# A change to a kernel

A Trainium2 kernel in raw Bass. Each change is traced through the code before it is run; then its result is given, and at the end why.

## The inputs

The reference program's inputs, by name, type and shape:

~~~text
L0_attn_hidden_states: float32 [1, 1024, 512]
L0_attn_W_in: float32 [2048, 512]
L0_attn_conv_w: float32 [1024, 4]
L0_attn_conv_b: float32 [1024]
L0_attn_Wx: float32 [64, 1024]
L0_attn_dt_ln_w: float32 [32]
L0_attn_b_ln_w: float32 [16]
L0_attn_c_ln_w: float32 [16]
L0_attn_Wdt: float32 [1024, 32]
L0_attn_dt_bias: float32 [1024]
L0_attn_A: float32 [1024, 16]
L0_attn_D_param: float32 [1024]
L0_attn_W_out: float32 [512, 1024]
L0_ffn_weight: float32 [512, 512]
L0_ffn_lora_A: float32 [8, 512, 16]
L0_ffn_lora_B: float32 [8, 16, 512]
L0_ffn_gw1: float32 [32, 512]
L0_ffn_gb1: float32 [32]
L0_ffn_ln_gamma: float32 [32]
L0_ffn_ln_beta: float32 [32]
L0_ffn_gw2: float32 [8, 32]
L0_ffn_gb2: float32 [8]
L0_c: float32 [1, 512]
L0_wmod: float32 [512, 3072]
~~~

## The kernel

This version passes the check below. Parts that the changes do not touch are left out, as marked.

~~~python
from contextlib import ExitStack
import concourse.bass as bass
from concourse import mybir
F32 = mybir.dt.float32
U32 = mybir.dt.uint32
ALU = mybir.AluOpType
ACT = mybir.ActivationFunctionType
AX_X = mybir.AxisListType.X
P = 128
T = 1024
H = 512
D = 1024
NS = 16
R = 32
KW = 4
NE, TOPK, ER, GH = 8, 2, 16, 32
# ... lines 17 to 19 left out
TC = 256
CHUNKS = T // TC
TT = TC // P
NT = T // P
KH = H // P
KD = D // P
PAIRS = KD // 2
UNITS = CHUNKS * NS
SLOTS = NS
SIDE = 4
N_DRIVE, N_DECAY, N_BREP = 3, 2, 2
NB = 2
XW = R + 2 * NS
CW, CB, DP, AC = 0, KD * KW, KD * KW + KD, KD * KW + 2 * KD
DCOLS = AC + NS * KD
# ... lines 35 to 54 stand in the diff
    return {n: (i % SIDE, i // SIDE + 1) for i, n in enumerate(names)}
def adaln_block(nc, x, w_in_u, w_in_g, dcols_d, w_x, w_dt, w_out, w_ffn, lora_a, lora_b, gw1, gw2,
                rows_d, c_d, w_mod, ident_d, iota_d, out):
    jobs = plan_jobs()
    b_scratch = nc.dram_tensor("b_scratch", (CHUNKS, NS, TC), F32, kind="Internal").ap()
    x2_scratch = nc.dram_tensor("x2_scratch", (T, H), F32, kind="Internal").ap()
    with ExitStack() as ctx:
# ... lines 62 to 65 left out
        wu = sb("wu", [P, KH, D])
        wg = sb("wg", [P, KH, D])
        wo = sb("wo", [P, KD, H])
# ... lines 69 to 71 left out
        wx = sb("wx", [P, KD, XW])
# ... lines 73 to 84 left out
        big = sb("big", [P, 6, KD * TC])
        wmod = big[:, :, :].rearrange("p a b -> p (a b)").rearrange("p (k n) -> p k n", k=KH)
        drive = [big[:, i, :].rearrange("p (d t) -> p d t", d=KD) for i in range(N_DRIVE)]
        acc = big[:, 3, :].rearrange("p (t d) -> p t d", t=TT)
        decay = [big[:, 4 + i, :].rearrange("p (d t) -> p d t", d=KD) for i in range(N_DECAY)]
# ... lines 90 to 93 left out
        xin = sb("xin", [P, TT, H])
        xn = sb("xn", [P, TT, H])
        hT = [sb(f"hT{i}", [P, KH, TC]) for i in range(2)]
        upre = [sb(f"upre{i}", [P, 2, KW - 1 + TC]) for i in range(2)]
        halo = sb("halo", [P, KD, KW - 1])
        xh = sb("xh", [P, KD, TC])
        u = [sb(f"u{i}", [P, KD, TC]) for i in range(2)]
        ssT = upre[0][0:XW, 0, 0:TC]
        bT = upre[1][0:R + NS, 0, 0:TC]
        ghT = upre[1][0:GH, 1, 0:TC]
# ... lines 104 to 108 left out
        delta = sb("delta", [P, KD, TC])
        du = sb("du", [P, KD, TC])
        brep = [sb(f"brep{i}", [P, NB, TC]) for i in range(N_BREP)]
        carry = sb("carry", [P, NS, KD])
        inj = [sb(f"inj{i}", [P, NS, KD]) for i in range(2)]
        stat = sb("stat", [P, TT, 6])
        mv = sb("mv", [P, TT, 2])
        rstd = sb("rstd", [P, TT, 1])
        mhalf = sb("mhalf", [P, 8])
        xres = sb("xres", [P, TT, H])
        gth = [sb(f"gth{i}", [P, 2, TC]) for i in range(2)]
        h2T = sb("h2T", [P, KH, TC])
        tmp = gth[0][:].rearrange("p i t -> p (i t)")
# ... lines 122 to 125 left out
        gh = sb("gh", [P, TT, GH])
# ... lines 127 to 139 left out
        stT = [ctx.enter_context(nc.psum_tensor(f"stT{i}", [P, KD * P], F32)) for i in range(2)]
        bank_ready = [sem(f"bank_ready{i}") for i in range(SIDE)]
        bank_free = [sem(f"bank_free{i}") for i in range(SIDE)]
        loads = ["c", "consts", "wm0", "wm1", "wm2", "wu", "wx", "wg", "wo", "wf", "small", "lora"]
        loaded = {n: sem(f"ld_{n}") for n in loads}
        n_load = {}
        xin_loaded, xres_loaded = sem("xin_loaded"), sem("xres_loaded")
# ... lines 147 to 153 left out
        var_ready, rstd_ready, xn_ready, xin_used = sem("var_ready"), sem("rstd_ready"), sem("xn_ready"), sem("xin_used")
        hT_ready, taps_ready, conv_done, halo_saved = sem("hT_ready"), sem("taps_ready"), sem("conv_done"), sem("halo_saved")
        tanh_ready, u_ready = sem("tanh_ready"), sem("u_ready")
        ssT_ready, ms_ready, rinv_ready, ssn_ready = sem("ssT_ready"), sem("ms_ready"), sem("rinv_ready"), sem("ssn_ready")
# ... lines 158 to 162 left out
        gth_ready, z_ready = sem("gth_ready"), sem("z_ready")
        x2_ready = sem("x2_ready")
        h2T_ready, x2m_ready = sem("h2T_ready"), sem("x2m_ready")
        gvar_ready, grstd_ready, gh_ready = sem("gvar_ready"), sem("grstd_ready"), sem("gh_ready")
# ... lines 167 to 169 left out
        def psum(name):
            return side[jobs[name][0]]
        def wait_job(eng, name):
            bank, nth = jobs[name]
            eng.wait_ge(bank_ready[bank], nth)
# ... lines 175 to 184 left out
            eng.wait_ge(loaded[name], 16 * n_load[name])
        def xn_front(c):
            return TT * (c + 1 + max(0, c - 2))
        def xn_back(c):
            return TT * (min(c + 3, CHUNKS) + c + 1)
        def slots():
# ... lines 191 to 200 stand in the diff
        block = ctx.enter_context(nc.Block())
        @block.sync
        def _(sp):
            def load(group, dst, src):
                n_load[group] = n_load.get(group, 0) + 1
                sp.dma_start(dst, src).then_inc(loaded[group], 16)
            load("c", ccol[:, 0, :], c_d)
            load("wm0", wmod[:, :, 0:1024], w_mod[:, :, 0:1024])
            xt = x.rearrange("(c t p) h -> c p t h", p=P, t=TT)
            sp.dma_start(xin[:], xt[0]).then_inc(xin_loaded, 16)
            load("consts", ident[:], ident_d)
            load("consts", iota[:], iota_d)
            load("consts", dcols[:], dcols_d)
            load("consts", rows[:], rows_d.broadcast_to([P, ROWS]))
            load("wu", wu[:], w_in_u)
            load("wx", wx[:], w_x)
            load("wx", wdt[:], w_dt)
# ... lines 218 to 231 stand in the diff
                if g % NB == 0 and 0 <= g < UNITS:
                    j = g // NB
                    if g % NS == 0:
                        sp.wait_ge(b_stored, 16 * (g // NS + 1))
                    if j >= N_BREP:
                        sp.wait_ge(drive_ready, NB * (j - N_BREP) + NB)
                    cc, n = g // NS, g % NS
                    src = b_scratch[cc:cc + 1, n:n + NB, :].broadcast_to([P, NB, TC])
                    sp.dma_start(brep[j % N_BREP][:], src).then_inc(brep_loaded[j % N_BREP], 16)
                if c == -1 and slot == 15:
                    load("wg", wg[:], w_in_g)
                    load("wo", wo[:], w_out)
                    load("wf", wf[:], w_ffn)
                    load("small", wg1[:], gw1)
# ... lines 246 to 252 stand in the diff
            sp.wait_ge(x2_stored, 16 * CHUNKS)
            sp.wait_ge(turned, TT * UNITS)
            sp.wait_ge(carried, UNITS - NS)
            sp.dma_start(x2r[:], x2_scratch.rearrange("(t p) h -> p t h", p=P)).then_inc(x2_back, 16)
            for t in range(NT):
                sp.wait_ge(fin_ready, t + 1)
                sp.dma_start(out[t * P:(t + 1) * P, :], fin[:, t % 4, :]).then_inc(out_stored[t % 4], 16)
            for i in range(4):
                sp.wait_ge(out_stored[i], 16 * NT // 4)
        @block.tensor
        def _(pe):
            def begin(name):
                bank, nth = jobs[name]
                if nth > 1:
                    pe.wait_ge(bank_free[bank], nth - 1)
                return side[bank]
            def end(name, ins):
                ins.then_inc(bank_ready[jobs[name][0]], 1)
            def mod_row(r):
                ps = begin(f"mod{r}")
                wait_load(pe, f"wm{r // 2}")
                for k in range(KH):
                    last = pe.matmul(ps[:, :], cbc[:, k, :], wmod[:, k, r * H:(r + 1) * H],
                                     start=(k == 0), stop=(k == KH - 1))
                end(f"mod{r}", last)
            def mod_cols(name, n_rows):
                ps = begin(name)
                pe.wait_ge(mrow_ready, n_rows)
                for i in range(2):
                    for k in range(KH):
                        last = pe.matmul(ps[:, i * KH + k:i * KH + k + 1], mrow[0:1, i, k * P:(k + 1) * P],
                                         ones[0:1, 0:1], start=True, stop=True)
                end(name, last)
            def turn_tokens(job, src):
                for j in range(2):
                    ps = begin(job(j))
                    for k in range(2):
                        for t in range(TT):
                            f = (2 * j + k) * P
                            last = pe.transpose(ps[:, k * TC + t * P:k * TC + (t + 1) * P],
                                                src[:, t, f:f + P], ident[:])
                    end(job(j), last)
            def project_pair(name, weights, q, rhs):
                ps = begin(name)
                for i in range(2):
                    d0 = (2 * q + i) * P
                    for k in range(KH):
# ... lines 300 to 333 stand in the diff
                        for i in range(2):
                            d0 = (2 * q + i) * P
# ... lines 336 to 343 stand in the diff
                        for i in range(2):
                            for t in range(TT):
                                d0 = (2 * q + i) * P
# ... lines 347 to 369 stand in the diff
                    wait_load(pe, "lora")
                    for t in range(TT):
                        for k in range(KH):
# ... lines 373 to 399 stand in the diff
                        last = pe.matmul(ps[:, t * NE:(t + 1) * NE], ghT[:, t * P:(t + 1) * P], wg2[:, :],
                                         start=True, stop=True)
                    end(f"gt.{c}", last)
            pe.wait_ge(consts_set, 1)
            wait_load(pe, "consts")
            pe.wait_ge(c_ready, 1)
            mod_row(SA)
            mod_row(CA)
            mod_cols("modA", 2)
# ... lines 409 to 418 stand in the diff
                    mod_cols("modB", 4)
                if 0 <= c < CHUNKS:
                    g = c * NS + slot
                    for t in range(TT):
                        k = TT * g + t
                        pe.wait_ge(scanned, g + 1)
                        if k >= 2:
                            pe.wait_ge(added, k - 1)
                        for d in range(KD):
                            last = pe.transpose(stT[k % 2][:, d * P:(d + 1) * P],
                                                drive[g % N_DRIVE][:, d, t * P:(t + 1) * P], ident[:])
                        last.then_inc(turned, 1)
            ps = begin("count")
            pe.wait_ge(hot_ready, 1)
            for t in range(NT):
                last = pe.matmul(ps[:, 0:TOPK * NE], ones[:], hot[:, t, :, :].rearrange("p k e -> p (k e)"),
                                 start=(t == 0), stop=(t == NT - 1))
            end("count", last)
            pe.wait_ge(lw_ready, 1)
            for j in range(2):
                ps = begin(f"lwT{j}")
                for i in range(NT // 2):
                    last = pe.transpose(ps[:, i * P:(i + 1) * P], lw[:, j * NT // 2 + i, :], ident[:])
                end(f"lwT{j}", last)
            for t in range(NT):
                ps = begin(f"lo{t}")
                pe.wait_ge(lwT_ready, t // (NT // 2) + 1)
                end(f"lo{t}", pe.matmul(ps[:, :], lwT[:, t, :], wlb[:, :], start=True, stop=True))
        @block.scalar
        def _(act):
            def evacuate_norm(job, dst, shift, ready):
                for j in range(2):
                    wait_job(act, job(j))
                    for i in range(2):
                        k = 2 * j + i
                        ins = act.activation(dst[:, k, :], psum(job(j))[:, i * TC:(i + 1) * TC], ACT.Identity,
                                             bias=mcol[:, shift, k:k + 1], scale=mcol[:, shift + 1, k:k + 1])
# ... lines 456 to 469 stand in the diff
                    wait_job(act, name)
                    if c >= 1 and q == 1:
                        act.wait_ge(b_stored, 16 * c)
                    if 4 * c + q >= 2:
                        act.wait_ge(conv_done, 4 * c + q - 1)
                        act.wait_ge(halo_saved, 4 * c + q - 1)
                    act.activation(upre[q % 2][:, :, KW - 1:], psum(name)[:, :].rearrange("p (i t) -> p i t", i=2),
                                   ACT.Copy).then_inc(taps_ready, 1)
                    for i in range(2):
                        d = 2 * q + i
                        ins = act.activation(xh[:, d, :], psum(name)[:, i * TC:(i + 1) * TC], ACT.Identity,
                                             bias=dcols[:, CB + d:CB + d + 1],
                                             scale=dcols[:, CW + d * KW + KW - 1:CW + d * KW + KW])
# ... lines 483 to 500 stand in the diff
                        act.wait_ge(b_stored, 16 * c)
                    act.activation(dtT[0:R, :], psum(name)[0:R, 0:TC], ACT.Copy).then_inc(dtT_ready, 1)
                    act.activation(bT[R:R + NS, :], psum(name)[R:R + NS, 0:TC], ACT.Copy).then_inc(bT_ready, 1)
# ... lines 504 to 510 stand in the diff
                        wait_job(act, f"dt{q}.{c}")
                        ins = act.activation(log[:, q * 512:(q + 1) * 512], psum(f"dt{q}.{c}")[:, :], ACT.Abs)
                        ins.then_inc(act_chain, 1)
                    act.wait_ge(act_chain, 5 * c + 4)
# ... lines 515 to 543 stand in the diff
                    act.sem_inc(free(f"ghT.{c}"), 1)
            wait_load(act, "c")
            act.activation(ccol[:, 1, :], ccol[:, 0, :], ACT.Tanh, scale=0.5).then_inc(c_tanh, 1)
            def mod_row_out(r, i, n):
                wait_job(act, f"mod{r}")
                act.activation(mrow[0:1, i, :], psum(f"mod{r}")[0:1, :], ACT.Copy,
                               ).then_inc(mrow_ready, 1)
                act.wait_ge(mrow_ready, n)
                act.sem_inc(free(f"mod{r}"), 1)
# ... lines 553 to 562 stand in the diff
                    mod_row_out(CBM, 1, 4)
                g = c * NS + slot + 2
                if 0 <= g < UNITS:
                    cc, n = g // NS, g % NS
                    if g == 0:
                        act.wait_ge(consts_set, 2)
                    if n == 0:
                        act.wait_ge(delta_ready, PAIRS * (cc + 1))
                    if g >= N_DECAY:
                        act.wait_ge(scanned, g - N_DECAY + 1)
                    for d in range(KD):
# ... lines 574 to 579 stand in the diff
            for j in range(2):
                wait_job(act, f"lwT{j}")
                half = NT // 2
                act.activation(lwT[:, j * half:(j + 1) * half, :].rearrange("p t n -> p (t n)"),
                               psum(f"lwT{j}")[:, :], ACT.Copy).then_inc(lwT_ready, 1)
                act.wait_ge(lwT_ready, j + 1)
                act.sem_inc(free(f"lwT{j}"), 1)
        @block.gpsimd
        def _(pool):
            chain = Chain(pool, pool_chain)
            pool.memset(mhalf[:], -0.5)
            chain(pool.memset(halo[:], 0.0))
# ... lines 592 to 617 stand in the diff
                    pool.wait_ge(u_ready, 2 * (c + 2))
                    pool.tensor_tensor(du[:], delta[:], u[(c + 1) % 2][:], ALU.mult).then_inc(du_ready, 1)
                g = c * NS + slot + 2
                if 0 <= g < UNITS:
                    j = g // NB
# ... lines 623 to 629 left out
                    pool.wait_ge(brep_loaded[j % N_BREP], 16 * (j // N_BREP + 1))
                    if g >= N_DRIVE:
                        pool.wait_ge(turned, TT * (g - N_DRIVE + 1))
                        if g - N_DRIVE < UNITS - NS:
                            pool.wait_ge(carried, g - N_DRIVE + 1)
# ... lines 635 to 640 stand in the diff
            state = {"var": 0}
            def norm_stats(src):
                for t in range(TT):
                    ins = dve.bn_stats(stat[:, t, :], src[:, t, :])
                chain(ins)
# ... lines 646 to 648 left out
                dve.tensor_scalar(rstd[:], mv[:, :, 1:2], LN_EPS, None, ALU.add).then_inc(var_ready, 1)
                state["var"] += 1
            def normalise(src):
                dve.wait_ge(rstd_ready, state["var"])
                for t in range(TT):
# ... lines 654 to 671 stand in the diff
                    for tap in range(KW - 1):
                        for i in range(2):
                            d = 2 * q + i
                            ins = dve.scalar_tensor_tensor(
                                out=xh[:, d, :], in0=pre[:, i, tap:tap + TC],
# ... lines 677 to 681 left out
                            chain(ins)
                    d = 2 * q + 1
                    chain(ins)
                    dve.scalar_tensor_tensor(
                        out=xh[:, d, :], in0=pre[:, 1, KW - 2:KW - 2 + TC],
# ... lines 687 to 700 stand in the diff
                    dve.sem_inc(free(name), 1)
                    chain(dve.tensor_tensor(sq[:], ss[:], ss[:], ALU.mult))
                    dve.tensor_reduce(rinv[:, :, 0], sq[:, :, 0:R], AX_X, ALU.add)
                    chain(dve.tensor_reduce(rinv[:, :, 1:3],
                                            sq[:, :, R:].rearrange("p t (g n) -> p t g n", n=NS), AX_X, ALU.add))
# ... lines 706 to 711 stand in the diff
                            ins = dve.scalar_tensor_tensor(
# ... lines 713 to 719 stand in the diff
                    for q in range(PAIRS):
                        ins = dve.scalar_tensor_tensor(
                            out=delta[:, 2 * q:2 * q + 2, :].rearrange("p d t -> p (d t)"),
                            in0=psum(f"dt{q}.{c}")[:, :], scalar=0.0,
                            in1=xh[:, 2 * q:2 * q + 2, :].rearrange("p d t -> p (d t)"),
                            op0=ALU.max, op1=ALU.add)
                        ins.then_inc(delta_ready, 1)
                    for q in range(PAIRS):
                        dve.wait_ge(delta_ready, PAIRS * c + q + 1)
                        dve.sem_inc(free(f"dt{q}.{c}"), 1)
                    if c >= 1:
# ... lines 731 to 739 stand in the diff
                            d = 2 * q + i
                            ins = dve.scalar_tensor_tensor(
                                out=uc[:, d, :], in0=uc[:, d, :], scalar=dcols[:, DP + d:DP + d + 1],
                                in1=psum(f"y{q}.{c}")[:, i * TC:(i + 1) * TC], op0=ALU.mult, op1=ALU.add)
                            if i == 0:
# ... lines 745 to 752 stand in the diff
                                                       op0=ALU.add, op1=ALU.mult))
                        dve.sem_inc(free(f"g{q}.{c}"), 1)
# ... lines 755 to 762 stand in the diff
                        dve.wait_ge(xres_loaded, 16 * (c + 1))
# ... lines 764 to 776 stand in the diff
                                            psum(name)[:, 0:TT * GH].rearrange("p (t n) -> p t n", t=TT), ALU.add))
                    dve.sem_inc(free(name), 1)
                    for t in range(TT):
                        ins = dve.bn_stats(stat2[:, t, :], gh[:, t, :])
                    chain(ins)
                    for t in range(TT):
# ... lines 783 to 788 stand in the diff
                                                ALU.subtract, ALU.mult)
                    chain(ins)
                    chain(dve.tensor_tensor(gh[:], gh[:], rows[:, None, R_GAM:R_GAM + GH].broadcast_to([P, TT, GH]),
                                            ALU.mult))
# ... lines 793 to 800 stand in the diff
                        dve.wait_ge(x2m_ready, TT * c + t)
# ... lines 802 to 808 stand in the diff
                                            psum(name)[:, 0:TT * NE].rearrange("p (t n) -> p t n", t=TT), ALU.add))
                    dve.sem_inc(free(name), 1)
                    for t in range(TT):
                        ins = dve.max(topv[:, TT * c + t, :], gates[:, t, :])
                    chain(ins)
# ... lines 814 to 816 left out
            def keep_last(g):
                if g < UNITS - NS:
# ... lines 819 to 821 left out
            def scan(g):
                dve.wait_ge(decay_ready, g + 1)
                dve.wait_ge(drive_ready, g + 1)
                v = drive[g % N_DRIVE]
                if g >= NS:
                    chain(dve.tensor_tensor(v[:, :, 0:1], v[:, :, 0:1],
                                            inj[g // NS % 2][:, g % NS, :].rearrange("p (d o) -> p d o", o=1), ALU.add))
                flat = v.rearrange("p d t -> p (d t)")
                dve.tensor_tensor_scan(flat, decay[g % N_DECAY].rearrange("p d t -> p (d t)"), flat, 0.0,
                                       ALU.mult, ALU.add).then_inc(scanned, 1)
# ... lines 832 to 846 left out
            def gate_row(r, dst):
                wait_job(dve, f"mod{r}")
                ps = psum(f"mod{r}")
                chain(dve.tensor_scalar(dst[:], ps[:, :], 0.0, 2.0, ALU.is_ge, ALU.mult))
                chain(dve.tensor_scalar(dst[:], dst[:], -1.0, None, ALU.add))
                chain(dve.tensor_scalar(tmp, ps[:, :], -1.0, None, ALU.mult))
                chain(dve.scalar_tensor_tensor(out=tmp, in0=ps[:, :], scalar=0.25, in1=tmp,
# ... lines 854 to 856 left out
            def mod_cols(name, i, n_ready):
                wait_job(dve, name)
                chain(dve.tensor_copy(mcol[:, i, :], psum(name)[:, 0:KH]))
                chain(dve.tensor_scalar(mcol[:, i + 1, :], psum(name)[:, KH:2 * KH], 1.0, None, ALU.add))
# ... lines 861 to 874 left out
            for c, slot in slots():
                g = c * NS + slot
                if 0 < g <= UNITS:
                    if slot == 0 and g < UNITS:
                        keep_last(g - 1)
# ... lines 880 to 895 stand in the diff
                    add_states(g - 1)
            chain(dve.tensor_copy(idx[:], topi[:, :, 0:TOPK]))
            dve.tensor_tensor(hot[:].rearrange("p t k e -> p (t k) e"),
                              idx[:].rearrange("p t (k o) -> p (t k) o", o=1).broadcast_to([P, NT * TOPK, NE]),
                              iota[:, None, :].broadcast_to([P, NT * TOPK, NE]), ALU.is_equal).then_inc(hot_ready, 1)
# ... lines 901 to 911 left out
            chain(dve.tensor_scalar(allowed[:].rearrange("p k e -> p (k e)"), psum("count")[:, 0:TOPK * NE],
# ... lines 913 to 919 left out
            dve.wait_ge(lt_ready, CHUNKS)
# ... lines 921 to 926 left out
            for t in range(NT):
# ... lines 928 to 931 left out
                chain(dve.tensor_tensor(fin[:, t % 4, :], gbr[:], psum(name)[:, :], ALU.mult))
                dve.sem_inc(free(name), 1)
                dve.tensor_tensor(fin[:, t % 4, :], fin[:, t % 4, :], x2r[:, t, :], ALU.add).then_inc(fin_ready, 1)
def kernel(**inputs):
# ... lines 936 to 941 left out
    def cols(v):
        return v.reshape(KD, P, -1).transpose(1, 0, 2).reshape(P, -1)
    w_in = a["L0_attn_W_in"].T
    a_cols = a["L0_attn_A"].reshape(KD, P, NS).transpose(1, 2, 0).reshape(P, -1)
# ... lines 946 to 976 left out
~~~

## The check

Each version is built for the chip and then run in the instruction-level simulator with its race detector on. The run must end, and the outputs must be finite and agree with the reference within bounds. A version can fail by a data race, a semaphore race, a deadlock, NaN or inf, wrong values, a read of memory that it has not written, or a refusal by the build. The simulator fills memory that was never written with NaN and refuses most reads of bytes that still belong to an earlier tile. The race detector takes semaphore waits and drains, with what follows from them, as order. Queue order serves between TensorE's matmuls and transposes, except in the row-tile case below; on another engine it does not order a compute instruction's write after an earlier compute instruction's read, whatever the distance. It also counts as data races, when nothing orders them, two engines on one PSUM bank and 32-partition quadrant, reads included; two matmuls from different row tiles of one tiling mode into one bank and quadrant; and two Pool instructions in which different Q7 cores both read or both write the same 16 partitions, the cores being counted from each operand's start partition. A wait on an engine's compute instruction covers its earlier compute instructions. Most reads of SBUF or PSUM bytes last written under another tensor's name are refused, padding included.

## Change 1, to the kernel above

~~~diff
--- before.py
+++ after.py
@@ -35,20 +35,31 @@
 R_LN, R_GB1, R_GAM, R_BET, R_GB2 = 0, XW, XW + GH, XW + 2 * GH, XW + 3 * GH
 ROWS = R_GB2 + NE
 SA, CA, GA, SB, CBM, GB = range(6)
-def front_slot(slot):
-    return {4: ["lnT0", "lnT1"], 5: ["u0"], 6: ["u1"], 7: ["u2"], 8: ["u3"], 10: ["xp"], 11: ["xpT"],
-            12: ["dbT"], 13: ["dt0", "dt1", "dt2", "dt3"]}.get(slot, [])
-def back_slot(slot):
-    return {1: ["y0", "y1", "y2", "y3"], 2: ["g0", "g1"], 3: ["g2", "g3"], 4: ["o0"], 5: ["o1"],
-            8: ["l2T0", "l2T1"], 9: ["gh", "la"], 10: ["m0"], 11: ["m1", "ghT"], 12: ["gt"]}.get(slot, [])
+TENSOR_STAGES = {
+    1: ["b:y", "b:g0"], 2: ["b:g1", "b:g2"], 3: ["b:g3", "f:lnT"], 4: ["f:u0", "f:u1"], 5: ["f:u2", "b:oa0"],
+    6: ["f:u3", "b:ob0"], 7: ["b:oa1", "b:ob1"], 9: ["f:xp"], 10: ["f:xpT", "b:l2T"], 11: ["b:gh", "b:m0"],
+    12: ["b:m1"], 13: ["f:dbT", "f:dt"], 14: ["b:la", "b:ghT"], 15: ["b:gt"]}
+SCALAR_STAGES = {
+    2: ["b:g0"], 3: ["b:g1", "b:g2", "f:lnT"], 4: ["b:g3", "f:u0", "f:u1"], 5: ["f:u2"], 6: ["f:u3"],
+    8: ["f:tanh"], 9: ["f:xp"], 10: ["b:l2T"], 13: ["f:dbT", "f:log"], 14: ["b:la", "b:ghT"], 15: ["f:first"]}
+VECTOR_STAGES = {
+    0: ["f:stats"], 1: ["f:norm", "b:skip"], 2: ["b:z0"], 3: ["b:z1", "b:z2"], 4: ["b:z3"],
+    5: ["f:conv0", "f:conv1"], 6: ["f:conv2"], 7: ["f:conv3", "b:o0"], 8: ["b:o1", "b:stats", "f:silu"],
+    9: ["b:norm"], 11: ["f:rms", "b:gate1"], 12: ["f:rmsn", "b:m0"], 13: ["b:gate2", "b:m1"],
+    14: ["f:delta"], 15: ["b:top"]}
+POOL_STAGES = {0: ["f:rstd"], 8: ["b:rstd"], 11: ["f:rms"], 12: ["b:rgate"]}
+SCALAR_STAGES_FIRST = (13,)
+JOBS_OF = {"y": ["y0", "y1", "y2", "y3"], "lnT": ["lnT0", "lnT1"], "l2T": ["l2T0", "l2T1"], "oa0": ["o0"], "ob0": [],
+           "oa1": ["o1"], "ob1": [], "dt": ["dt0", "dt1", "dt2", "dt3"]}
 def plan_jobs():
     names = ["mod0", "mod1", "modA"]
     for c in range(-1, CHUNKS + 1):
         for slot in range(SLOTS):
-            if c > 0:
-                names += [f"{j}.{c - 1}" for j in back_slot(slot)]
-            if c + 1 < CHUNKS:
-                names += [f"{j}.{c + 1}" for j in front_slot(slot)]
+            for stage in TENSOR_STAGES.get(slot, []):
+                part, stage = stage.split(":")
+                of = c + 1 if part == "f" else c - 1
+                if 0 <= of < CHUNKS:
+                    names += [f"{j}.{of}" for j in JOBS_OF.get(stage, [stage])]
             if c == -1 and slot == 8:
                 names += ["mod2", "mod3", "mod4", "mod5", "modB"]
     names += ["count"] + [f"lwT{j}" for j in range(2)] + [f"lo{t}" for t in range(NT)]
@@ -191,10 +202,13 @@
             for c in range(-1, CHUNKS + 1):
                 for slot in range(SLOTS):
                     yield c, slot
-        def in_front(c):
-            return c + 1 < CHUNKS
-        def in_back(c):
-            return c > 0
+        def stages(table, c, slot, front, back):
+            for stage in table.get(slot, []):
+                part, stage = stage.split(":")
+                if part == "f" and c + 1 < CHUNKS:
+                    front(c + 1, stage)
+                if part == "b" and c >= 1:
+                    back(c - 1, stage)
         def wait_mod_done(eng):
             for r in range(2, 6):
                 wait_job(eng, f"mod{r}")
@@ -218,14 +232,14 @@
             load("wm1", wmod[:, :, 1024:2048], w_mod[:, :, 1024:2048])
             load("wm2", wmod[:, :, 2048:3072], w_mod[:, :, 2048:3072])
             for c, slot in slots():
-                if in_front(c) and slot == 0 and c >= 0:
-                    sp.wait_ge(xin_used, c + 1)
-                    sp.dma_start(xin[:], xt[c + 1]).then_inc(xin_loaded, 16)
-                if in_back(c) and slot == 0:
+                if c + 2 < CHUNKS and slot == 4:
+                    sp.wait_ge(xin_used, c + 2)
+                    sp.dma_start(xin[:], xt[c + 2]).then_inc(xin_loaded, 16)
+                if c >= 1 and slot == 0:
                     if c >= 2:
                         sp.wait_ge(x2_stored, 16 * (c - 1))
                     sp.dma_start(xres[:], xt[c - 1]).then_inc(xres_loaded, 16)
-                if in_front(c) and slot == 12:
+                if c + 1 < CHUNKS and slot == 13:
                     sp.wait_ge(bT_ready, c + 2)
                     sp.dma_start(b_scratch[c + 1], bT[R:R + NS, :]).then_inc(b_stored, 16)
                 g = c * NS + slot + 2
@@ -246,7 +260,7 @@
                     load("small", wg2[:], gw2)
                     load("lora", wla[:], lora_a)
                     load("lora", wlb[:], lora_b)
-                if in_back(c) and slot == 12:
+                if c >= 1 and slot == 14:
                     sp.wait_ge(x2m_ready, TT * c)
                     sp.dma_start(x2_scratch.rearrange("(c t p) h -> c p t h", p=P, t=TT)[c - 1],
                                  xres[:]).then_inc(x2_stored, 16)
@@ -300,34 +314,34 @@
                         last = pe.matmul(ps[:, i * TC:(i + 1) * TC], weights[:, k, d0:d0 + P], rhs[:, k, :],
                                          start=(k == 0), stop=(k == KH - 1))
                 end(name, last)
-            def front(c, slot):
-                if slot == 4:
+            def front(c, stage):
+                if stage == "lnT":
                     pe.wait_ge(xn_ready, xn_front(c))
                     turn_tokens(lambda j: f"lnT{j}.{c}", xn)
-                if 5 <= slot <= 8:
+                if stage[0] == "u":
                     pe.wait_ge(hT_ready, KH * (c + 1))
-                    project_pair(f"u{slot - 5}.{c}", wu, slot - 5, hT[c % 2])
-                if slot == 10:
+                    project_pair(f"{stage}.{c}", wu, int(stage[1]), hT[c % 2])
+                if stage == "xp":
                     ps = begin(f"xp.{c}")
                     pe.wait_ge(u_ready, 2 * (c + 1))
                     for k in range(KD):
                         last = pe.matmul(ps[0:XW, 0:TC], wx[:, k, :], u[c % 2][:, k, :],
                                          start=(k == 0), stop=(k == KD - 1))
                     end(f"xp.{c}", last)
-                if slot == 11:
+                if stage == "xpT":
                     ps = begin(f"xpT.{c}")
                     pe.wait_ge(ssT_ready, c + 1)
                     for t in range(TT):
                         last = pe.transpose(ps[:, t * XW:(t + 1) * XW], ssT[:, t * P:(t + 1) * P],
                                             ident[0:XW, 0:XW])
                     end(f"xpT.{c}", last)
-                if slot == 12:
+                if stage == "dbT":
                     ps = begin(f"dbT.{c}")
                     pe.wait_ge(ssn_ready, c + 1)
                     for t in range(TT):
                         last = pe.transpose(ps[0:R + NS, t * P:(t + 1) * P], ssn[c % 2][:, t, 0:R + NS], ident[:])
                     end(f"dbT.{c}", last)
-                if slot == 13:
+                if stage == "dt":
                     pe.wait_ge(dtT_ready, c + 1)
                     for q in range(PAIRS):
                         ps = begin(f"dt{q}.{c}")
@@ -336,8 +350,8 @@
                             last = pe.matmul(ps[:, i * TC:(i + 1) * TC], wdt[:, d0:d0 + P], dtT[:, :],
                                              start=True, stop=True)
                         end(f"dt{q}.{c}", last)
-            def back(c, slot):
-                if slot == 1:
+            def back(c, stage):
+                if stage == "y":
                     pe.wait_ge(added, TT * NS * (c + 1))
                     for q in range(PAIRS):
                         ps = begin(f"y{q}.{c}")
@@ -347,23 +361,23 @@
                                 last = pe.transpose(ps[:, i * TC + t * P:i * TC + (t + 1) * P],
                                                     acc[:, t, d0:d0 + P], ident[:])
                         end(f"y{q}.{c}", last)
-                if slot in (2, 3):
+                if stage in ("g0", "g1", "g2", "g3"):
                     wait_load(pe, "wg")
-                    for q in (2 * slot - 4, 2 * slot - 3):
-                        project_pair(f"g{q}.{c}", wg, q, hT[c % 2])
-                if slot in (4, 5):
-                    t = slot - 4
-                    ps = begin(f"o{t}.{c}")
+                    project_pair(f"{stage}.{c}", wg, int(stage[1]), hT[c % 2])
+                if stage[0] == "o":
+                    t, first = int(stage[2]), stage[1] == "a"
+                    ps = begin(f"o{t}.{c}") if first else psum(f"o{t}.{c}")
                     wait_load(pe, "wo")
                     pe.wait_ge(z_ready, PAIRS * (c + 1))
-                    for k in range(KD):
+                    for k in range(KD)[:KD // 2] if first else range(KD)[KD // 2:]:
                         last = pe.matmul(ps[:, :], u[c % 2][:, k, t * P:(t + 1) * P], wo[:, k, :],
                                          start=(k == 0), stop=(k == KD - 1))
-                    end(f"o{t}.{c}", last)
-                if slot == 8:
+                    if not first:
+                        end(f"o{t}.{c}", last)
+                if stage == "l2T":
                     pe.wait_ge(xn_ready, xn_back(c))
                     turn_tokens(lambda j: f"l2T{j}.{c}", xn)
-                if slot == 9:
+                if stage == "gh":
                     ps = begin(f"gh.{c}")
                     pe.wait_ge(h2T_ready, KH * (c + 1))
                     wait_load(pe, "small")
@@ -373,27 +387,28 @@
                             last = pe.matmul(ps[:, t * GH:(t + 1) * GH], h2T[:, k, t * P:(t + 1) * P],
                                              wg1[:, k, :], start=(k == 0), stop=(k == KH - 1))
                     end(f"gh.{c}", last)
+                if stage == "la":
                     ps = begin(f"la.{c}")
                     for t in range(TT):
                         for k in range(KH):
                             last = pe.matmul(ps[:, t * P:(t + 1) * P], h2T[:, k, t * P:(t + 1) * P],
                                              wla[:, k, :], start=(k == 0), stop=(k == KH - 1))
                     end(f"la.{c}", last)
-                if slot in (10, 11):
-                    t = slot - 10
+                if stage in ("m0", "m1"):
+                    t = int(stage[1])
                     ps = begin(f"m{t}.{c}")
                     wait_load(pe, "wf")
                     for k in range(KH):
                         last = pe.matmul(ps[:, :], h2T[:, k, t * P:(t + 1) * P], wf[:, k, :],
                                          start=(k == 0), stop=(k == KH - 1))
                     end(f"m{t}.{c}", last)
-                if slot == 11:
+                if stage == "ghT":
                     ps = begin(f"ghT.{c}")
                     pe.wait_ge(gh_ready, c + 1)
                     for t in range(TT):
                         last = pe.transpose(ps[0:GH, t * P:(t + 1) * P], gh[:, t, :], ident[:])
                     end(f"ghT.{c}", last)
-                if slot == 12:
+                if stage == "gt":
                     ps = begin(f"gt.{c}")
                     pe.wait_ge(ghT_ready, c + 1)
                     for t in range(TT):
@@ -409,10 +424,7 @@
             wait_load(pe, "wu")
             wait_load(pe, "wx")
             for c, slot in slots():
-                if in_back(c):
-                    back(c - 1, slot)
-                if in_front(c):
-                    front(c + 1, slot)
+                stages(TENSOR_STAGES, c, slot, front, back)
                 if c == -1 and slot == 8:
                     for r in (GA, SB, CBM, GB):
                         mod_row(r)
@@ -456,14 +468,14 @@
                         ins.then_inc(ready, 1)
                     act.wait_ge(ready, evacuate_norm.n + 2 * j + 2)
                     act.sem_inc(free(job(j)), 1)
-            def front(c, slot):
-                if slot == 4:
+            def front(c, stage):
+                if stage == "lnT":
                     if c == 0:
                         act.wait_ge(mcol_ready, 1)
                     evacuate_norm.n = KH * c
                     evacuate_norm(lambda j: f"lnT{j}.{c}", hT[c % 2], 0, hT_ready)
-                if 5 <= slot <= 8:
-                    q = slot - 5
+                if stage[0] == "u":
+                    q = int(stage[1])
                     name = f"u{q}.{c}"
                     if c == 0 and q == 0:
                         act.wait_ge(c_ready, 2)
@@ -483,18 +495,18 @@
                         ins.then_inc(taps_ready, 1)
                     act.wait_ge(taps_ready, 3 * (4 * c + q + 1))
                     act.sem_inc(free(name), 1)
-                if slot == 9:
+                if stage == "tanh":
                     act.wait_ge(conv_done, 4 * (c + 1))
                     for j in range(2):
                         act.activation(u[c % 2][:, 4 * j:4 * j + 4, :], xh[:, 4 * j:4 * j + 4, :],
                                        ACT.Tanh).then_inc(tanh_ready, 1)
-                if slot == 10:
+                if stage == "xp":
                     wait_job(act, f"xp.{c}")
                     act.wait_ge(halo_saved, 4 * (c + 1))
                     act.activation(ssT[:, :], psum(f"xp.{c}")[0:XW, 0:TC], ACT.Copy).then_inc(ssT_ready, 1)
                     act.wait_ge(ssT_ready, c + 1)
                     act.sem_inc(free(f"xp.{c}"), 1)
-                if slot == 12:
+                if stage == "dbT":
                     name = f"dbT.{c}"
                     wait_job(act, name)
                     if c >= 1:
@@ -504,7 +516,7 @@
                     act.wait_ge(dtT_ready, c + 1)
                     act.wait_ge(bT_ready, c + 1)
                     act.sem_inc(free(name), 1)
-                if slot == 13:
+                if stage == "log":
                     act.wait_ge(u_ready, 2 * (c + 1))
                     log = xh[:, :, :].rearrange("p d t -> p (d t)")
                     for q in range(PAIRS):
@@ -515,29 +527,29 @@
                     act.activation(log, log, ACT.Exp, scale=-1.0).then_inc(act_chain, 1)
                     act.wait_ge(act_chain, 5 * c + 5)
                     act.activation(log, log, ACT.Ln, bias=1.0).then_inc(log_ready, 1)
-                if slot == 15 and c >= 1:
+                if stage == "first" and c >= 1:
                     act.wait_ge(first_ready, c)
                     act.activation(inj[c % 2][:], inj[c % 2][:], ACT.Exp).then_inc(first_exp, 1)
-            def back(c, slot):
-                if slot in (2, 3):
-                    for q in (2 * slot - 4, 2 * slot - 3):
-                        wait_job(act, f"g{q}.{c}")
-                        if 4 * c + q >= 2:
-                            act.wait_ge(z_ready, 4 * c + q - 1)
-                        act.activation(gth[q % 2][:].rearrange("p i t -> p (i t)"), psum(f"g{q}.{c}")[:, :],
-                                       ACT.Tanh, scale=0.5).then_inc(gth_ready, 1)
-                if slot == 8:
+            def back(c, stage):
+                if stage in ("g0", "g1", "g2", "g3"):
+                    q = int(stage[1])
+                    wait_job(act, f"g{q}.{c}")
+                    if 4 * c + q >= 2:
+                        act.wait_ge(z_ready, 4 * c + q - 1)
+                    act.activation(gth[q % 2][:].rearrange("p i t -> p (i t)"), psum(f"g{q}.{c}")[:, :],
+                                   ACT.Tanh, scale=0.5).then_inc(gth_ready, 1)
+                if stage == "l2T":
                     if c == 0:
                         act.wait_ge(mcol_ready, 2)
                     evacuate_norm.n = KH * c
                     evacuate_norm(lambda j: f"l2T{j}.{c}", h2T, 2, h2T_ready)
-                if slot == 9:
+                if stage == "la":
                     wait_job(act, f"la.{c}")
                     act.activation(lt[:, TT * c:TT * c + TT, :].rearrange("p t n -> p (t n)"),
                                    psum(f"la.{c}")[:, 0:TT * P], ACT.Copy).then_inc(lt_ready, 1)
                     act.wait_ge(lt_ready, c + 1)
                     act.sem_inc(free(f"la.{c}"), 1)
-                if slot == 11:
+                if stage == "ghT":
                     wait_job(act, f"ghT.{c}")
                     act.activation(ghT[:, :], psum(f"ghT.{c}")[0:GH, 0:TC], ACT.Copy).then_inc(ghT_ready, 1)
                     act.wait_ge(ghT_ready, c + 1)
@@ -553,10 +565,8 @@
             mod_row_out(SA, 0, 1)
             mod_row_out(CA, 1, 2)
             for c, slot in slots():
-                if in_back(c):
-                    back(c - 1, slot)
-                if in_front(c):
-                    front(c + 1, slot)
+                if slot in SCALAR_STAGES_FIRST:
+                    stages(SCALAR_STAGES, c, slot, front, back)
                 if c == -1 and slot == 8:
                     act.wait_ge(mcol_ready, 1)
                     mod_row_out(SB, 0, 3)
@@ -574,6 +584,8 @@
                         ins = act.activation(decay[g % N_DECAY][:, d, 1:], delta[:, d, 1:], ACT.Exp,
                                              scale=dcols[:, AC + n * KD + d:AC + n * KD + d + 1])
                     ins.then_inc(decay_ready, 1)
+                if slot not in SCALAR_STAGES_FIRST:
+                    stages(SCALAR_STAGES, c, slot, front, back)
             act.wait_ge(diff_ready, 1)
             act.activation(ediff[:, :, 1:2], ediff[:, :, 0:1], ACT.Exp).then_inc(ediff_ready, 1)
             act.wait_ge(decay_ready, UNITS)
@@ -592,26 +604,30 @@
             chain(pool.memset(dtT[R:R + 1, :], 1.0))
             chain(pool.memset(ones[:], 1.0))
             pool.sem_inc(consts_set, 1)
-            n_var = 0
             def rsqrt(dst, src, n, done):
                 pool.tensor_tensor(dst, src, mhalf[:, 0:n].rearrange("p (t o) -> p t o", t=TT),
                                    ALU.pow).then_inc(done, 1)
-            for c, slot in slots():
-                if in_front(c) and slot == 3:
+            n_var = 0
+            def front(c, stage):
+                nonlocal n_var
+                if stage == "rstd":
                     n_var += 1
                     pool.wait_ge(var_ready, n_var)
                     rsqrt(rstd[:], rstd[:], TT, rstd_ready)
-                if in_front(c) and slot == 11:
-                    pool.wait_ge(ms_ready, c + 2)
+                if stage == "rms":
+                    pool.wait_ge(ms_ready, c + 1)
                     rsqrt(rinv[:], rinv[:], 3 * TT, rinv_ready)
-                if in_back(c) and slot == 6:
+            def back(c, stage):
+                nonlocal n_var
+                if stage == "rstd":
                     n_var += 1
                     pool.wait_ge(var_ready, n_var)
                     rsqrt(rstd[:], rstd[:], TT, rstd_ready)
-                if in_back(c) and slot == 10:
-                    pool.wait_ge(gvar_ready, c)
+                if stage == "rgate":
+                    pool.wait_ge(gvar_ready, c + 1)
                     rsqrt(rstd2[:], rstd2[:], TT, grstd_ready)
-                if in_front(c) and slot == 14:
+            for c, slot in slots():
+                if c + 1 < CHUNKS and slot == 14:
                     if c >= 0:
                         pool.wait_ge(drive_ready, NS * (c + 1))
                     pool.wait_ge(delta_ready, PAIRS * (c + 2))
@@ -635,6 +651,7 @@
                     pool.tensor_tensor(drive[g % N_DRIVE], du[:],
                                        brep[j % N_BREP][:, g % NB:g % NB + 1, :].broadcast_to([P, KD, TC]),
                                        ALU.mult).then_inc(drive_ready, 1)
+                stages(POOL_STAGES, c, slot, front, back)
         @block.vector
         def _(dve):
             chain = Chain(dve, dve_chain)
@@ -654,18 +671,19 @@
                     ins = dve.tensor_scalar(xn[:, t, :], src[:, t, :], mv[:, t, 0:1], rstd[:, t, :],
                                             ALU.subtract, ALU.mult)
                     ins.then_inc(xn_ready, 1)
-            def front(c, slot):
-                if slot == 3:
+            def front(c, stage):
+                if stage == "stats":
                     dve.wait_ge(xin_loaded, 16 * (c + 1))
                     norm_stats(xin)
+                if stage == "norm":
                     if c >= 1:
                         for j in range(2):
                             wait_job(dve, f"l2T{j}.{c - 3}" if c >= 3 else f"lnT{j}.{c - 1}")
                     normalise(xin)
                     dve.wait_ge(xn_ready, xn_front(c))
                     dve.sem_inc(xin_used, 1)
-                if 5 <= slot <= 8:
-                    q = slot - 5
+                if stage[:4] == "conv":
+                    q = int(stage[4])
                     pre = upre[q % 2]
                     dve.wait_ge(taps_ready, 3 * (4 * c + q + 1))
                     chain(dve.tensor_copy(pre[:, :, 0:KW - 1], halo[:, 2 * q:2 * q + 2, :]))
@@ -687,14 +705,14 @@
                         scalar=dcols[:, CW + d * KW + KW - 2:CW + d * KW + KW - 1],
                         in1=xh[:, d, :], op0=ALU.mult, op1=ALU.add).then_inc(conv_done, 1)
                     dve.tensor_copy(halo[:, 2 * q:2 * q + 2, :], pre[:, :, TC:TC + KW - 1]).then_inc(halo_saved, 1)
-                if slot == 9:
+                if stage == "silu":
                     for j in range(2):
                         dve.wait_ge(tanh_ready, 2 * c + j + 1)
                         s = slice(4 * j, 4 * j + 4)
                         flat = lambda a: a[:, s, :].rearrange("p d t -> p (d t)")
                         dve.scalar_tensor_tensor(out=flat(u[c % 2]), in0=flat(u[c % 2]), scalar=1.0,
                                                  in1=flat(xh), op0=ALU.add, op1=ALU.mult).then_inc(u_ready, 1)
-                if slot == 11:
+                if stage == "rms":
                     name = f"xpT.{c}"
                     wait_job(dve, name)
                     chain(dve.tensor_copy(ss[:].rearrange("p t n -> p (t n)"), psum(name)[:, 0:TT * XW]))
@@ -706,6 +724,7 @@
                     dve.tensor_scalar(rinv[:, :, 0], rinv[:, :, 0], 1.0 / R, RMS_EPS, ALU.mult, ALU.add)
                     chain(dve.tensor_scalar(rinv[:, :, 1:3], rinv[:, :, 1:3], 1.0 / NS, RMS_EPS, ALU.mult, ALU.add))
                     dve.sem_inc(ms_ready, 1)
+                if stage == "rmsn":
                     dve.wait_ge(rinv_ready, c + 1)
                     for t in range(TT):
                         for g, (a, b) in enumerate(((0, R), (R, R + NS), (R + NS, XW))):
@@ -713,7 +732,7 @@
                                 out=ssn[c % 2][:, t, a:b], in0=ss[:, t, a:b], scalar=rinv[:, t, g:g + 1],
                                 in1=rows[:, R_LN + a:R_LN + b], op0=ALU.mult, op1=ALU.mult)
                     ins.then_inc(ssn_ready, 1)
-                if slot == 14:
+                if stage == "delta":
                     dve.wait_ge(log_ready, c + 1)
                     if c >= 1:
                         dve.wait_ge(decay_ready, NS * c)
@@ -731,9 +750,9 @@
                         dve.tensor_tensor(inj[c % 2][:], dcols[:, AC:AC + NS * KD].rearrange("p (n d) -> p n d", n=NS),
                                           delta[:, :, 0:1].rearrange("p d o -> p o d").broadcast_to([P, NS, KD]),
                                           ALU.mult).then_inc(first_ready, 1)
-            def back(c, slot):
+            def back(c, stage):
                 uc = u[c % 2]
-                if slot == 1:
+                if stage == "skip":
                     for q in range(PAIRS):
                         wait_job(dve, f"y{q}.{c}")
                         for i in range(2):
@@ -745,8 +764,8 @@
                                 continue
                         chain(ins)
                         dve.sem_inc(free(f"y{q}.{c}"), 1)
-                if slot in (2, 3):
-                    for q in (2 * slot - 4, 2 * slot - 3):
+                if stage[0] == "z":
+                    for q in (int(stage[1]),):
                         dve.wait_ge(gth_ready, 4 * c + q + 1)
                         g2 = gth[q % 2][:].rearrange("p i t -> p (i t)")
                         chain(dve.scalar_tensor_tensor(out=g2, in0=g2, scalar=1.0, in1=psum(f"g{q}.{c}")[:, :],
@@ -755,8 +774,8 @@
                         z = uc[:, 2 * q:2 * q + 2, :].rearrange("p i t -> p (i t)")
                         dve.scalar_tensor_tensor(out=z, in0=g2, scalar=0.5, in1=z,
                                                  op0=ALU.mult, op1=ALU.mult).then_inc(z_ready, 1)
-                if slot in (5, 6):
-                    t = slot - 5
+                if stage in ("o0", "o1"):
+                    t = int(stage[1])
                     name = f"o{t}.{c}"
                     wait_job(dve, name)
                     if t == 0:
@@ -764,13 +783,13 @@
                     chain(dve.tensor_tensor(tmp, gar[:], psum(name)[:, :], ALU.mult))
                     dve.sem_inc(free(name), 1)
                     chain(dve.tensor_tensor(xres[:, t, :], xres[:, t, :], tmp, ALU.add))
-                if slot == 6:
+                if stage == "stats":
                     norm_stats(xres)
-                if slot == 7:
+                if stage == "norm":
                     for j in range(2):
                         wait_job(dve, f"lnT{j}.{c + 2}" if c + 2 < CHUNKS else f"l2T{j}.{c - 1}")
                     normalise(xres)
-                if slot == 10:
+                if stage == "gate1":
                     name = f"gh.{c}"
                     wait_job(dve, name)
                     chain(dve.tensor_tensor(gh[:], rows[:, None, R_GB1:R_GB1 + GH].broadcast_to([P, TT, GH]),
@@ -783,6 +802,7 @@
                         ins = dve.bn_aggr(mv2[:, t, :], stat2[:, t, :])
                     chain(ins)
                     dve.tensor_scalar(rstd2[:], mv2[:, :, 1:2], LN_EPS, None, ALU.add).then_inc(gvar_ready, 1)
+                if stage == "gate2":
                     dve.wait_ge(grstd_ready, c + 1)
                     for t in range(TT):
                         ins = dve.tensor_scalar(gh[:, t, :], gh[:, t, :], mv2[:, t, 0:1], rstd2[:, t, :],
@@ -793,8 +813,8 @@
                     chain(dve.tensor_tensor(gh[:], gh[:], rows[:, None, R_BET:R_BET + GH].broadcast_to([P, TT, GH]),
                                             ALU.add))
                     dve.tensor_scalar(gh[:], gh[:], 0.0, None, ALU.max).then_inc(gh_ready, 1)
-                if slot in (11, 12):
-                    t = slot - 11
+                if stage in ("m0", "m1"):
+                    t = int(stage[1])
                     name = f"m{t}.{c}"
                     wait_job(dve, name)
                     if t > 0:
@@ -802,7 +822,7 @@
                     chain(dve.tensor_tensor(tmp, gbr[:], psum(name)[:, :], ALU.mult))
                     dve.sem_inc(free(name), 1)
                     dve.tensor_tensor(xres[:, t, :], xres[:, t, :], tmp, ALU.add).then_inc(x2m_ready, 1)
-                if slot == 13:
+                if stage == "top":
                     name = f"gt.{c}"
                     wait_job(dve, name)
                     chain(dve.tensor_tensor(gates[:], rows[:, None, R_GB2:R_GB2 + NE].broadcast_to([P, TT, NE]),
@@ -880,16 +900,13 @@
                         dve.wait_ge(carried, NS * c)
                         dve.wait_ge(first_exp, c)
                         chain(dve.tensor_tensor(inj[c % 2][:], inj[c % 2][:], carry[:], ALU.mult))
-                if in_back(c):
-                    back(c - 1, slot)
-                if in_front(c):
-                    front(c + 1, slot)
+                if 0 <= g < UNITS:
+                    scan(g)
+                stages(VECTOR_STAGES, c, slot, front, back)
                 if c == -1 and slot == 8:
                     gate_row(GA, gar)
                     gate_row(GB, gbr)
                     mod_cols("modB", 2, 2)
-                if 0 <= g < UNITS:
-                    scan(g)
                 if 0 < g <= UNITS:
                     if not (slot == 0 and g < UNITS):
                         keep_last(g - 1)
~~~

### Trace

1. The hunks, in order.
- `front_slot`/`back_slot` become four stage tables, and `plan_jobs` walks `TENSOR_STAGES`. Touched: the four side PSUM banks, `bank_ready`, `bank_free`.
- `in_front`/`in_back` become `stages`.
- Sync: the `xin` load moves to slot 4, the `b_scratch` store to 13, the `x2` store to 14.
- TensorE: `g` moves to slots 1-3 and `lnT` to 3. The `u` pairs go to 4-6. `o0` and `o1` are split into halves over slots 5-7; `xp` is at 9, `la` at 14, `ghT` at 14, `gt` at 15.
- ScalarE: tanh moves from slot 9 to 8. Stages run after the decay, except in slot 13. Buffers `hT`, `upre`, `xh`, `u`, `gth`.
- Pool: `rsqrt` stages run after the drive product. Touched: `rstd`, `rinv`, `rstd2`.
- VectorE: stats and norm, rms and rmsn, gate1 and gate2 are split. `scan(g)` now precedes the stages, and `keep_last`/`add_states` still follow them.

2. Does the plan match TensorE's issue order? With both parts live the plan gives y0-y3, g0 | g1 g2 | g3 lnT0 lnT1 | u0 u1 | u2 o0 | u3 | o1 | xp | xpT l2T0 l2T1 | gh m0 | m1 | dbT dt0-dt3 | la ghT | gt. That is 31 jobs. The engine walks the same table, and `ob0`/`ob1` add no job. At c=-1 the `mod2`..`modB` jobs follow slot 8 in both places. They agree.

3. Is the split accumulation sound? `oa0` runs k=0..3 with start at k=0, then `u3` runs in another bank (indices 13 and 14 modulo 4), then `ob0` runs k=4..7 and signals. The PSUM page of the Trainium skill confines the clearing of bits to the written bank, so `u3` leaves the sum intact. For `o1` both halves are adjacent.

4. Can bank reuse deadlock? Job i waits for the free of job i-4.
- g0 needs y0, freed by `skip` in slot 1.
- lnT1 needs g1, freed by z1 in slot 3; its tanh precedes `f:lnT` on ScalarE.
- u1 needs g3, freed by z3 in slot 4. xpT needs o0 (slot 7), and l2T1 needs o1 (slot 8).
- m0 needs xpT (rms, slot 11). dt1 needs m0 (slot 12), dt2 needs m1 (slot 13), and dt3 needs dbT, freed on ScalarE before the log.
- la needs dt0 (delta, slot 14), which needs `log_ready` from slot 13. Because slot 13 runs its stages first, this resolves.
- At c=-1, modB needs mod2, freed by `gate_row(GA)` after silu. Silu needs tanh, which comes after `mod_row_out(CBM)`, and that needs only mod4. No cycle is found.

5. Pool and scan. In slot s Pool's drive for unit g+2 waits for `carried` of unit g-1, which `keep_last` gives after VectorE's stages of slot s. VectorE's stages must then not wait for Pool's stage of the same slot. Norm in slot 1 waits for `rstd` of slot 0. Slot 9 waits on 8, rmsn in 12 on 11, gate2 in 13 on 12. Each is one slot later, so it closes.

6. Single buffers across the splits. Between stats and norm (slots 0-1 and 8-9) no stage writes `stat`, `mv` or `rstd`. `xin` is reloaded in slot 4 after `sp.wait_ge(xin_used, c + 2)`; at c=-1 that is 1, given by the norm of chunk 0, and `xt[1]` is loaded. At c=1 it is 3, then `xt[3]`. Closed.

7. `hT`: in loop 1, lnT of chunk 2 overwrites `hT[0]`, which g0..g3 of chunk 0 read. TensorE issues g3 before lnT in slot 3, and ScalarE waits for the lnT job. A wait on a TensorE instruction covers its earlier ones, so this closes.

8. The aliases of `upre`. `ghT` (slot 14) is read by gt (slot 15), and the next write by u1 in slot 4 follows `wait_job` on a later TensorE job. `bT` is guarded by `act.wait_ge(b_stored, 16 * c)` at q==1. `ssT` is guarded by `halo_saved` and later by the u0 job. All close.

9. `u`: in loop 1, back works on chunk 0 and front on chunk 2, both in `u[0]`. The reader is `pe.matmul(ps[:, :], u[c % 2][:, k, t * P:(t + 1) * P], wo...)`, with o1 in slot 7. The new writer is ScalarE's `act.activation(u[c % 2][:, 4 * j:4 * j + 4, :], xh..., ACT.Tanh)` in slot 8. What orders the write after the o1 read?
- Its own wait is `act.wait_ge(conv_done, 4 * (c + 1))`, here 12. The twelfth increment is conv3 of chunk 2 on VectorE in slot 7. It waits for `taps_ready` of u3, hence for the u3 job. Formerly u3 ran in slot 8, after o0 and o1 (slots 4, 5), so this wait covered both. Now TensorE issues u3 in slot 6, before ob0, oa1 and ob1. The chain ends before all three.

10. Is there another path through the decay issued just before tanh in slot 8? There g = 16+10 = 26, and `act.wait_ge(scanned, g - N_DECAY + 1)` waits for 25, the scan of unit 24, VectorE's slot 8. That scan follows VectorE's slot 7, where `b:o0` waited for job o0, so ob0 is covered. It precedes the stages of slot 8, where `b:o1` waits for job o1. Had the scan stayed after the stages, it would have covered o1; the move removes that too.

11. Could slot 7's tail cover o1? `add_states(g - 1)` there handles unit 22, turned at the end of TensorE's slot 6, before oa1. Its body is left out; its argument is unit 22. The scan of unit 24 also needs Pool's drive of unit 24, issued in Pool's slot 6 with `pool.wait_ge(turned, TT * (g - N_DRIVE + 1))`, which is unit 21 and earlier still. ScalarE has no stage in slot 7, and its slot 7 decay waits for the scan of unit 23, also earlier. No printed wait carries o1's completion to ScalarE before tanh.

12. Is the overlap real? Tanh with j=0 writes blocks 0..3 and j=1 writes 4..7 over all 256 tokens. The o1 matmuls read all eight blocks at tokens 128..255, on the same 128 partitions. The engines run independently and only semaphores order them, as the overview of the Trainium skill states. The same pair recurs in loop 2 with `u[1]`. VectorE's silu is safe, as it follows its own wait for o1; the earlier ScalarE write is not.

13. The remaining places. `tmp` shares `gth[0]`: o0 uses it in slot 7 after z2 and intervening chain waits, and the next g0 tanh waits for a job that depends on VectorE's later skip. `h2T` is read by la in slot 14 and rewritten in the next slot 10 after the l2T job. `xh` is rewritten by u0 after ScalarE has waited for `delta_ready` in slot 14. These close.

14. Weighing: the deadlock, value and space suspicions close. The fault that remains is ScalarE's tanh overwriting `u[c % 2]` with no order against TensorE's o1 matmuls. The missing order is present on every schedule, though wrong values would depend on timing. The forecast is a data race on `u0` in loop 1, slot 8. The residual doubt lies in the unprinted lines of `add_states`.

Verdict before the run: it fails with a data race (chance of passing: 7 in 100).

### Result

The version failed with a data race.

~~~text
RaceCondition: Single-core race (core 0)
WRITE(u0) without proper synchronization with prior op READ(u0) which is PE instruction #625, but this WRITE is only synchronized with PE instructions through #624.
Prior Instruction I-999 :  PE Matmult wait:S[z_ready]>=4 out=[dt.float32@side1_set:[[512, 128], [1, 512]]] in=[dt.float32@wo_set:[[4096, 128], [1, 512]], dt.float32@u0_set+128:[[2048, 128], [1, 128]]] start_tensor_calc=True stop_tensor_calc=False tile_size=(128, 128) tile_position=(0, 0) 
Current Instruction I-2915 : ACT Activation wait:S[conv_done]>=12 out=[dt.float32@u0_set:[[2048, 128], [1, 1024]]] in=[dt.float32@xh_set:[[2048, 128], [1, 1024]], 0, 1, 0] func=ActivationFunctionType.Tanh  update:S[tanh_ready]++1
~~~

## Trying a fix

Step 9 found it. PE instruction #625 is oa1's opening matmul (`u0_set+128`, `start_tensor_calc=True`). ACT's Tanh, waiting on `conv_done` >= 12, is ordered only through #624. ScalarE must wait for job `o1` of chunk c - 2 before tanh; no other printed place shows this slip.

~~~diff
--- before.py
+++ after.py
@@ -497,4 +497,6 @@
                     act.sem_inc(free(name), 1)
                 if stage == "tanh":
+                    if c >= 2:
+                        wait_job(act, f"o1.{c - 2}")
                     act.wait_ge(conv_done, 4 * (c + 1))
                     for j in range(2):
~~~

Job `o1` signals on the last matmul of `ob1`, so the wait covers all o0 and o1 reads of `u[c % 2]` before either tanh half. TensorE reaches it in slot 7 with bank `u1` freed in slot 4 and z3 done, none needing this tanh, so no deadlock should arise. Later increments of that bank follow on TensorE's own queue. Remaining risk: the run stopped in loop 1, so a later fault or left-out alias may have been hidden. Chance of passing: 86 in 100.

The patched version passed the check.

The run confirms that ordering tanh after `o1` removes the race and that the wait does not deadlock; no second fault showed. The patched version was not run on a chip. The patch cures the fault with one wait. For chunks 2 and 3 it gives up any overlap of tanh with the o1 matmuls of two chunks earlier; all of the stage moves stay. No other printed place needs mending.

## Why change 1 failed

The rule is the check's: semaphore waits and what follows from them give order between engines. Before the change u3 was issued in slot 8, after o1 in slot 5, so the wait on `conv_done` led back to a TensorE job behind all the reads of `u[c % 2]`. A chip is open to harm too: the Trainium skill's architecture overview calls unsynchronised access to the same memory a real hazard. Whether values are spoiled there would depend on timing, and it was not tried.

The trace in hindsight. The forecast was right, and step 9 decided it. Step 10 found the extra path through `scanned` 25 that covers `ob0` but not o1. The message's boundary lies where step 11 puts the end of unit 22's 16 transposes, just before `oa1`; a wait in the left-out body of `add_states` likely accounts for it. Step 10's aside about a scan left after the stages describes no version that could run: with tanh behind the decay, `silu` would wait for tanh, tanh for that scan, and the scan for `silu`. Recounted: g = 26 in slot 8 of loop 1, the scan of unit 24, `turned` 44 for the drive of unit 24, and 31 jobs with o0, u3 and o1 at indices 13, 14 and 15. These counts hold. Steps 1 and 5 place `keep_last` after the stages; in slot 0, while `g < UNITS`, it runs before them. Step 6 says that no stage writes `rstd` between stats and norm, but Pool's `rstd` stage rewrites it there by design, between `var_ready` and `rstd_ready`; no other stage does. Step 4 credits the release of `la` to slot 13 running its stages first. By the printed waits that order is not needed for it: the decay of slot 13 waits for the scan of that slot's own unit, which VectorE issues without waiting for the log. The result settles the doubt in steps 11 and 14 about `add_states`: it gives ScalarE no order after o1. Step 4's `gate_row` free also rests on left-out lines; the patched version ran through it.

To carry over. When stages of a software pipeline are moved between slots, recheck each overwrite of a shared buffer. A wait that covered the last reader only because the instruction it leads back to was issued after that reader on the same engine loses that cover once the instruction moves ahead. The overwrite is then unordered unless some other chain of waits leads past the reader.
